# Convolution stage of the fused attention and 3x3 convolution kernel: one buffer per transformed plane, reordered high and low halves, and a new scratch layout with the kept strips in the attention buffers

A Trainium2 kernel in raw Bass, reviewed for correctness before it was run.

## The reference

~~~python
import numpy as np
import jax
import jax.numpy as jnp
def _softmax(x, axis=-1):
    return jax.nn.softmax(x, axis=axis)
def _gelu(x):
    return jax.nn.gelu(x, approximate=True)
def _silu(x):
    return jax.nn.silu(x)
def _sigmoid(x):
    return jax.nn.sigmoid(x)
def _layernorm(x, axis=-1, eps=1e-05):
    m = jnp.mean(x, axis=axis, keepdims=True)
    v = jnp.var(x, axis=axis, keepdims=True)
    return (x - m) / jnp.sqrt(v + eps)
def _scatter_add(tgt, idx, src, axis=0):
    return tgt.at[idx].add(src)
def _segment_sum(src, seg, n):
    return jax.ops.segment_sum(src, seg, n)
kernel_name = 'mk_conv_preact_d2_conv_nchw256_r2_909901'
def setup_inputs(seed: int=0):
    np.random.seed(seed)
    _w = jnp.asarray
    def _rec_inputs():
        import jax
        import jax.numpy as jnp
        _gk = jax.random.key(seed)
        x = -0.000125 + 0.9999 * jax.random.normal(jax.random.fold_in(_gk, 1), (2, 128, 128, 128), jnp.float32)
        return x
    x = _rec_inputs()
    def _L0_conv_setup():
        import jax, jax.numpy as jnp
        import numpy as np
        DIM = 128
        NUM_HEADS = 16
        WS = 8
        key = jax.random.key(seed)
        ks = jax.random.split(key, 6)
        B, C, H, W = (2, DIM, 128, 128)
        std = 1.0 / np.sqrt(C)
        x = jax.random.normal(ks[0], (B, C, H, W), dtype=jnp.float32)
        ac_w = jax.random.normal(ks[1], (C,), dtype=jnp.float32) * std
        ac_b = jax.random.normal(ks[2], (C,), dtype=jnp.float32) * 0.01
        qkv_w = jax.random.normal(ks[3], (3 * C, C), dtype=jnp.float32) * std
        proj_w = jax.random.normal(ks[4], (C, C), dtype=jnp.float32) * std
        proj_b = jax.random.normal(ks[5], (C,), dtype=jnp.float32) * 0.01
        return {'x': x, 'ac_w': ac_w, 'ac_b': ac_b, 'qkv_w': qkv_w, 'proj_w': proj_w, 'proj_b': proj_b}
    _L0_conv_all = _L0_conv_setup()
    _L0_conv_in = {k: v for k, v in _L0_conv_all.items() if k in ('ac_w', 'ac_b', 'qkv_w', 'proj_w', 'proj_b')}
    del _L0_conv_all
    def _L1_conv_setup():
        import jax, jax.numpy as jnp
        import numpy as np
        key = jax.random.key(seed)
        k1, k2, k3 = jax.random.split(key, 3)
        B, C, H, Wd = (16, 128, 56, 56)
        inp = jax.random.normal(k1, (B, C, H, Wd), dtype=jnp.float32)
        W = jax.random.normal(k2, (C, C, 3, 3), dtype=jnp.float32) / np.sqrt(C * 9)
        bias = jax.random.uniform(k3, (C, 1, 1), dtype=jnp.float32)
        return {'inp': inp, 'W': W, 'bias': bias}
    _L1_conv_all = _L1_conv_setup()
    _L1_conv_in = {k: v for k, v in _L1_conv_all.items() if k in ('W', 'bias')}
    del _L1_conv_all
    return {'x': x, 'L0_conv_ac_w': _L0_conv_in['ac_w'], 'L0_conv_ac_b': _L0_conv_in['ac_b'], 'L0_conv_qkv_w': _L0_conv_in['qkv_w'], 'L0_conv_proj_w': _L0_conv_in['proj_w'], 'L0_conv_proj_b': _L0_conv_in['proj_b'], 'L1_conv_W': _L1_conv_in['W'], 'L1_conv_bias': _L1_conv_in['bias']}
def reference(x, L0_conv_ac_w, L0_conv_ac_b, L0_conv_qkv_w, L0_conv_proj_w, L0_conv_proj_b, L1_conv_W, L1_conv_bias):
    import jax
    import jax.numpy as jnp
    def _L0_conv_ref(x, ac_w, ac_b, qkv_w, proj_w, proj_b):
        import jax, jax.numpy as jnp
        import numpy as np
        DIM = 128
        NUM_HEADS = 16
        WS = 8
        B, C, H, W = x.shape
        N = NUM_HEADS
        hd = C // N
        ws = WS
        scale = hd ** (-0.5)
        nh, nw = (H // ws, W // ws)
        g = (x * ac_w[None, :, None, None] + ac_b[None, :, None, None]) * x
        g = jnp.clip(g, 0.0, 6.0)
        qkv = jnp.einsum('bchw,dc->bdhw', g, qkv_w)
        qkv = qkv.reshape(B, 3, N, hd, nh, ws, nw, ws)
        qkv = qkv.transpose(1, 0, 4, 6, 2, 5, 7, 3).reshape(3, B * nh * nw, N, ws * ws, hd)
        q, k, v = (qkv[0], qkv[1], qkv[2])
        attn = jnp.einsum('wnqd,wnkd->wnqk', q, k) * scale
        attn = jax.nn.softmax(attn, axis=-1)
        o = jnp.einsum('wnqk,wnkd->wnqd', attn, v)
        o = o.reshape(B, nh, nw, N, ws, ws, hd)
        o = o.transpose(0, 3, 6, 1, 4, 2, 5).reshape(B, C, H, W)
        out = jnp.einsum('bchw,dc->bdhw', o, proj_w) + proj_b[None, :, None, None]
        return out
    def _L1_conv_ref(inp, W, bias):
        import jax, jax.numpy as jnp
        import numpy as np
        out = jax.lax.conv_general_dilated(inp, W, window_strides=(1, 1), padding=((1, 1), (1, 1)), dimension_numbers=('NCHW', 'OIHW', 'NCHW'))
        return out + bias[None]
    def _gn(v, G=32, eps=1e-05):
        B_, C_, H_, W_ = v.shape
        g = v.reshape(B_, G, C_ // G, H_, W_)
        m = jnp.mean(g, axis=(2, 3, 4), keepdims=True)
        s = jnp.var(g, axis=(2, 3, 4), keepdims=True)
        return ((g - m) / jnp.sqrt(s + eps)).reshape(v.shape)
    def _ln_c(v, eps=1e-06):
        m = jnp.mean(v, axis=1, keepdims=True)
        s = jnp.var(v, axis=1, keepdims=True)
        return (v - m) / jnp.sqrt(s + eps)
    def _ln_t(v, eps=1e-05):
        m = jnp.mean(v, axis=-1, keepdims=True)
        s = jnp.var(v, axis=-1, keepdims=True)
        return (v - m) / jnp.sqrt(s + eps)
    def _to_tokens(v):
        B_, C_, H_, W_ = v.shape
        return v.reshape(B_, C_, H_ * W_).transpose(0, 2, 1)
    def _from_tokens(t, like):
        B_, C_, H_, W_ = like.shape
        return t.transpose(0, 2, 1).reshape(B_, C_, H_, W_)
    x = x + _L0_conv_ref(_gn(x), L0_conv_ac_w, L0_conv_ac_b, L0_conv_qkv_w, L0_conv_proj_w, L0_conv_proj_b)
    x = x + _L1_conv_ref(_gn(x), L1_conv_W, L1_conv_bias)
    return x
_drawn_inputs = setup_inputs
def setup_inputs(seed=0):
    import zlib
    import numpy as np
    out = dict(_drawn_inputs(seed))
    spreads = {}
    factors = {'L0_conv_ac_b': 40.345, 'L0_conv_proj_b': 5.661}
    for name, (base, spread) in spreads.items():
        noise = np.random.default_rng([zlib.crc32(name.encode()), seed]).standard_normal(out[name].shape)
        drawn = base * np.exp(spread * noise) if base else spread * noise
        out[name] = jnp.asarray(drawn.astype(out[name].dtype))
    for name, factor in factors.items():
        out[name] = (out[name] * factor).astype(out[name].dtype)
    return out
~~~

## The kernel before

This version passed the check below.

Parts that the change does not touch are left out, as marked.

~~~python
from contextlib import ExitStack
import concourse.bass as bass
from concourse import mybir
F32 = mybir.dt.float32
F16 = mybir.dt.float16
ALU = mybir.AluOpType
ACT = mybir.ActivationFunctionType
AX = mybir.AxisListType
P = 128
BATCH = 2
C = 128
SIDE = 128
PIX = SIDE * SIDE
HEADS, HD, WS = 16, 8, 8
WIN = WS * WS
GROUPS, GC = 32, 4
EPS = 1e-5
UW = 8
UT = UW * WIN
UCOL = UW * WS
ACROSS = SIDE // UCOL
UNITS = PIX // UT
HG, HJ = 4, 4
PAIRS = UW // 2
PARTS = 3
ROWS = HJ * HD * PARTS
MROWS = 2 * HJ
HP = HEADS // 2
VC = 4 * HD
BUFS = 3
G_MAX = 6.0
PAIR_MAX = 4096.0
QKV_SCALE = PAIR_MAX / (G_MAX * C)
CONV_SCALE = 256.0
TINY = 1e-12
CROWS = 8
CUNITS = SIDE // CROWS
HALO = CROWS + 2
WIDE = SIDE + 2
TAPS = 9
PLANES = 4
ROW_TAPS = 3
MATS = PLANES * ROW_TAPS
PAIRED = SIDE // 2
LOADS = 8
AHEAD = 4
def build(nc, x, ac_w, ac_b, qkv_w, proj_w, proj_b, conv_w, conv_b, out):
    stackd = nc.dram_tensor("stack_scratch", [BUFS, 2, P, PARTS, UT], F16, kind="Internal").ap()
    maxd = nc.dram_tensor("max_scratch", [BUFS, PAIRS * HEADS, 2, P], F16, kind="Internal").ap()
    zerod = nc.dram_tensor("zero_scratch", [MROWS, HG, UT], F16, kind="Internal").ap()
    ctx = ExitStack()
    with ctx:
        def sb(name, shape, dt=F32):
            return ctx.enter_context(nc.sbuf_tensor(name, shape, dt))
        img = sb("img", [P, SIDE, SIDE])
        q_stack = sb("q_stack", [P, BUFS, HG, UT], F16)
        k_stack = sb("k_stack", [P, BUFS, HG, HJ, UT], F16)
        v_ext = sb("v_ext", [P, BUFS, UW, HP, VC])
        g_hi = sb("g_hi", [P, BUFS, UW, 2, WIN], F16)
        g_lo = sb("g_lo", [P, BUFS, UW, 2, WIN], F16)
        w_hi = sb("w_hi", [P, 3, P], F16)
        w_lo = sb("w_lo", [P, 3, P], F16)
        pw = sb("pw", [P, 2, P])
        c_hi = sb("c_hi", [P, MATS, P], F16)
        c_lo = sb("c_lo", [P, MATS, P], F16)
        ident = sb("ident", [P, P])
        share = sb("share", [P, P])
        vecs = sb("vecs", [P, 4])
        st = sb("st", [P, UNITS, 6])
        sc = sb("sc", [P, 24])
        cf = sb("cf", [P, 12])
        am = sb("am", [P, 8])
        ws = sb("ws", [P, 8])
        m_all = sb("m_all", [P, 2, HG, PAIRS, HJ])
        m_pair = sb("m_pair", [PAIRS * HEADS, 2, P], F16)
        work = sb("work", [P, 9236])
        def part(at, n):
            return work[:, at:at + n]
        aff = part(0, 512)
        gpre = part(512, 512)
        g32 = part(1024, 512)
        qk = part(1536, 1024).bitcast(F16).rearrange("p (s t) -> p s t", s=4)
        probs = part(2580, 2 * 512).rearrange("p (s t) -> p s t", s=2)
        sums = [part(3604, 512), part(4116, 512)]
        guess = [part(4628, 512), part(5140, 512)]
        recip = [part(5652, 512), part(6164, 512)]
        res = part(6676, 512)
        o_n = part(7188, 1024).rearrange("p (w a q) -> p w a q", w=UW, a=2)
        cx = part(0, HALO * WIDE).rearrange("p (r c) -> p r c", r=HALO)
        plane = [part(1300 + i * 640, 640).rearrange("p (r c) -> p r c", r=HALO) for i in range(2)]
        x_hi = part(2580, 1280).bitcast(F16).rearrange("p (i r c) -> p i r c", i=PLANES, r=HALO)
        x_lo = part(3860, 1280).bitcast(F16).rearrange("p (i r c) -> p i r c", i=PLANES, r=HALO)
        c_out = [part(5140 + i * 1024, 1024).rearrange("p (r c) -> p r c", r=CROWS) for i in range(2)]
        kept = [part(7188 + i * 1024, 1024).rearrange("p (r c) -> p r c", r=CROWS) for i in range(2)]
        raw_qkv = part(0, 384).rearrange("p (t c) -> p t c", t=3)
        raw_proj = part(384, 256).rearrange("p (a c r) -> p a c r", a=2, c=4)
        raw_conv = part(640, C * TAPS).rearrange("p (i k) -> p i k", k=TAPS)
        mixed = part(1792, 2 * ROW_TAPS * C).rearrange("p (m k i) -> p m k i", m=2, k=ROW_TAPS)
        outer = part(2560, ROW_TAPS * C).rearrange("p (k i) -> p k i", k=ROW_TAPS)
        middle = part(2944, ROW_TAPS * C).rearrange("p (k i) -> p k i", k=ROW_TAPS)
        ones = work[0:2, 3328:3328 + P]
        ps = ctx.enter_context(nc.psum_tensor("ps", [P, 8, 512], F32))
        S_B, ST_B, PV_B, GA, GB = 0, 2, 4, 6, 7
        NORM = 0
        m4 = sb("m4", [P, HJ])
        names = {}
        def sem(name, per=1):
            s = ctx.enter_context(nc.semaphore(name))
            names[name] = (s, per)
            return s
        aff_done = sem("aff_done"); gpre_done = sem("gpre_done"); g32_done = sem("g32_done")
        g_hi_done = sem("g_hi_done", 2); g_lo_done = sem("g_lo_done", 2)
        q_done = sem("q_done"); k_done = sem("k_done"); v_done = sem("v_done", 2)
        q_hi_done = sem("q_hi_done"); q_lo_done = sem("q_lo_done")
        k_hi_done = sem("k_hi_done"); k_lo_done = sem("k_lo_done")
        v_out = sem("v_out", 4)
        qk_sent = sem("qk_sent", 32); stack_in = sem("stack_in", 96)
# ... lines 118 to 124 left out
        bn_done = sem("bn_done")
        cx_done = sem("cx_done"); even_planes = sem("even_planes", 2); odd_planes = sem("odd_planes", 2)
        x_hi_done = sem("x_hi_done", PLANES); x_lo_done = sem("x_lo_done", PLANES)
        conv_done = sem("conv_done", PLANES); m0_out = sem("m0_out"); m1_out = sem("m1_out"); m2_out = sem("m2_out", 2)
        m3_out = sem("m3_out"); cadd_done = sem("cadd_done")
        out_done = sem("out_done", 16); next_in = sem("next_in", 16); nbn_done = sem("nbn_done")
        settled = sem("settled")
# ... lines 132 to 137 left out
        COUNTED = [n for n in names if n not in (
            "settled zeros_out w_in kept_done pool_set pe_step act_step dve_step coef_ready pads_zero "
            "amax_done diag_done scaled_done aggr_done gmean_done dev_done gvar_done var_done root_done".split()) and not n.startswith("x_in")]
        def after(eng, s, unit, k=None):
            name = next(n for n, (h, _) in names.items() if h is s)
# ... lines 143 to 151 left out
        def iterations(eng, b, one, late=None):
# ... lines 153 to 156 left out
            for i in range(-4, first):
                if i == -2 and late:
                    late()
                one(i, i % BUFS, active(i))
# ... lines 161 to 165 left out
        def conv_units(eng, b, one):
            one(0, 0, True, False)
            one(1, 1, False, False)
            with eng.Fori(0, (CUNITS - 4) // 2) as t:
                one(t * 2 + 2, 0, False, False)
                one(t * 2 + 3, 1, False, False)
            for t in range(CUNITS - 2, CUNITS):
                one(t, t % 2, False, t == CUNITS - 1)
        def key_major(row, by_window=False):
            if by_window:
                return row.rearrange("p (w k) -> p k w", w=UW)
            return row.rearrange("p (k w) -> p k w", w=UW)
        def peeled(i, k):
            return isinstance(i, int) and i == k
        def before_last(t):
            return 1 if peeled(t, CUNITS - 2) else 0
        def column(buf, s):
            return buf[:, :, s:s + SIDE - 1:2]
        def outputs(buf, s):
            return buf.rearrange("p r (c e) -> p (r c) e", e=2)[:, :, s]
        def v_heads(bank, parity):
            rows = slice(64 * parity, 64 * parity + 64)
            return ps[rows, bank, :].rearrange("p (w h e d) -> p w h e d", w=4, e=2, d=HD)[:, :, :, parity, :]
        A_SLOPE, A_OFF, A_MEAN, C_SLOPE, C_OFF = 0, 1, 2, 3, 4
        S_QKV, S_CONV, R_QKV, R_CONV, R_EXP, R_RES, R_MINUS = 0, 1, 2, 3, 4, 5, 6
        @block.sync
        def _(sp):
# ... lines 193 to 207 left out
            sp.wait_ge(act_step, 9)
            for b in range(BATCH):
                def one(i, m, on):
                    n = i + b * UNITS
# ... lines 212 to 238 left out
                iterations(sp, b, one)
                def store(t, par):
                    n = t + b * CUNITS
                    after(sp, cadd_done, n)
                    after(sp, out_done, n - 1)
                    sp.dma_start(out[b, :, bass.ds(t * CROWS, CROWS), :], c_out[par][:, :, :]).then_inc(out_done, 16)
                def conv_one(t, par, top, bottom):
                    n = t + b * CUNITS
                    def refill(s, event):
                        sp.dma_start(img[:, bass.ds(s * CROWS, CROWS), :],
                                     x[b + 1, :, bass.ds(s * CROWS, CROWS), :]).then_inc(event, 16)
                    if b + 1 < BATCH and peeled(t, CUNITS - 2):
                        after(sp, cx_done, n + 1)
                        sp.wait_ge(kept_done, 2)
                        for e in range(2):
                            refill(t + e, x_in[e])
                    if not top:
                        store(t - 1, 1 - par)
                    if b + 1 < BATCH and not top and not bottom:
                        after(sp, cx_done, n)
                        after(sp, next_in, t - 2)
                        refill(t - 1, next_in)
                    if bottom:
                        store(t, par)
                conv_units(sp, b, conv_one)
            after(sp, out_done, BATCH * CUNITS - 1)
        @block.gpsimd
        def _(pool):
# ... lines 267 to 307 left out
            for b in range(BATCH):
                def one(i, m, on):
# ... lines 310 to 316 left out
                    if "H" in on:
                        after(pool, g_hi_done, n + 3)
                        for e in range(2):
                            g.tensor_tensor(g_lo[:, m, :, e, :], g32.rearrange("p (w q) -> p w q", w=UW),
                                            g_hi[:, m, :, e, :], ALU.subtract).then_inc(g_lo_done, 1)
                    if "D" in on:
                        nearness(n, 0)
                    if "R" in on:
                        row, col = pixels(i - 1)
                        here = img[:, bass.ds(row, WS), bass.ds(col, UCOL)]
                        after(pool, res_done, n - 1)
                        g.tensor_tensor(here, here, res.rearrange("p (r c) -> p r c", r=WS), ALU.add).then_inc(x1_done, 1)
                def last_unit():
                    residual(CUNITS - 1, b * CUNITS - 1, 1, kept[1])
                iterations(pool, b, one, late=last_unit if b else None)
                def residual(t, n, par, strip=None):
                    after(pool, m3_out, n)
                    after(pool, m2_out, n)
                    x1 = img[:, bass.ds(t * CROWS, CROWS), :] if strip is None else strip[:, :, :]
                    g.tensor_tensor(c_out[par][:, :, :], c_out[par][:, :, :], x1, ALU.add).then_inc(cadd_done, 1)
                def conv_one(t, par, top, bottom):
                    n = t + b * CUNITS
                    more = b + 1 < BATCH
                    def odd_plane(k, t, n):
                        after(pool, cx_done, n)
                        after(pool, x_lo_done, n - 1 + k, PLANES - 2 * k)
                        if peeled(t, CUNITS - 1):
                            pool.wait_ge(pads_zero, 4 * b + 4)
                        a, c = ((1, 2), (1, 3))[k]
                        g.tensor_tensor(plane[1], column(cx, a), column(cx, c),
                                        (ALU.add, ALU.subtract)[k]).then_inc(odd_planes, 1)
                    if more and top:
                        after(pool, x1_done, (b + 1) * UNITS - 1)
                        after(pool, proj_done, (b + 1) * UNITS - 1)
                        for e in range(2):
                            r0 = (CUNITS - 2 + e) * CROWS
                            g.tensor_copy(kept[e][:, :, :], img[:, r0:r0 + CROWS, :]).then_inc(kept_done, 1)
                        pool.wait_ge(kept_done, 2)
                    if top:
                        pool.wait_ge(pads_zero, 4 * b + 3)
                        odd_plane(0, t, n)
                        odd_plane(1, t, n)
                    if not bottom:
                        odd_plane(0, t + 1, n + 1)
                    if not bottom:
                        odd_plane(1, t + 1, n + 1)
                    if not top:
                        residual(t - 1, n - 1, 1 - par, kept[0] if more and bottom else None)
                    if bottom and not more:
                        residual(t, n, par)
                conv_units(pool, b, conv_one)
        @block.scalar
        def _(act):
            a = nc.scalar
# ... lines 371 to 376 left out
            act.wait_ge(pe_step, 3)
            a.copy(w_hi[:, :, :], ps[:, 0, 0:3 * P].rearrange("p (t d) -> p t d", t=3)).then_inc(act_step, 1)
            act.wait_ge(pe_step, 4)
            a.copy(pw[:, :, :], ps[:, 1, 0:2 * P].rearrange("p (t d) -> p t d", t=2)).then_inc(act_step, 1)
            for j in range(MATS // 4):
                act.wait_ge(pe_step, 5 + j)
                a.copy(c_hi[:, 4 * j:4 * j + 4, :], ps[:, 2 + j, :].rearrange("p (t d) -> p t d", d=P)).then_inc(act_step, 1)
            act.wait_ge(pool_set, 12)
            for j in range(HJ):
                rows = k_stack[ROWS:ROWS + MROWS, :, :, j, :].rearrange("p m g t -> p (m g) t")
                a.activation(rows, rows, ACT.Identity, bias=m4[ROWS:ROWS + MROWS, j:j + 1]).then_inc(act_step, 1)
            for b in range(BATCH):
                root(2 * b)
                act.preload_act_table_set("natural_log_exp_and_others")
                def one(i, m, on):
# ... lines 392 to 402 left out
                    def v_copies(h):
                        mb = (m + 2) % BUFS
                        if peeled(i, -2) and b == 0 and h == 0:
                            act.wait_ge(pool_set, 16)
                        after(act, v_done, n + 2, h + 1)
                        after(act, pv_done, n + 2 - BUFS)
                        for parity in range(2):
                            a.copy(v_ext[64 * parity:64 * parity + 64, mb, 4 * h:4 * h + 4, :, HD * parity:HD * parity + HD],
                                   v_heads(GA + h, parity)).then_inc(v_out, 1)
                    if "B" in on:
                        after(act, q_done, n + 2)
                        after(act, qk_sent, n + 1)
                        a.copy(qk[:, 1, :], ps[:, GA, :]).then_inc(q_hi_done, 1)
                    if "R" in on:
                        guesses(n - 1, 1)
                    if "B" in on:
                        after(act, k_done, n + 2)
                        a.copy(key_major(qk[:, 2, :]), key_major(ps[:, GB, :], True)).then_inc(k_hi_done, 1)
                    if "D" in on:
                        exps(0)
                        exps(1)
                    if "B" in on:
                        v_copies(0)
                    if "D" in on:
                        exps(2)
                    if "H" in on:
                        after(act, g32_done, n + 3)
                        after(act, v_done, n)
                        for e in range(2):
                            a.copy(g_hi[:, m, :, e, :], g32.rearrange("p (w q) -> p w q", w=UW)).then_inc(g_hi_done, 1)
                    if "D" in on:
                        exps(3)
                    if "B" in on:
                        v_copies(1)
                    if "D" in on:
                        exps(4)
                    if "G" in on:
                        row, col = pixels(i + 4)
                        if peeled(i, -4):
                            act.wait_ge(coef_ready, 2 * b + 1)
                            after(act, x_lo_done, b * CUNITS - 1)
                        after(act, gpre_done, n + 3)
                        a.activation(aff.rearrange("p (r c) -> p r c", r=WS), img[:, bass.ds(row, WS), bass.ds(col, UCOL)],
                                     ACT.Identity, scale=cf[:, A_SLOPE:A_SLOPE + 1], bias=cf[:, A_OFF:A_OFF + 1]).then_inc(aff_done, 1)
                    if "D" in on:
                        exps(5)
                        exps(6)
                    if "C" in on:
                        after(act, mt_done, n + 1)
                        after(act, m_sent, n)
                        a.mul(m_pair[:, 0, :], ps[0:PAIRS * HEADS, GA, 0:P], 1.0 / PAIR_MAX).then_inc(m_hi_done, 1)
                    if "D" in on:
                        exps(7)
                        guesses(n, 0)
                    if "R" in on:
                        after(act, proj_done, n - 1)
                        after(act, x1_done, n - 2)
                        a.activation(res.rearrange("p (y n x) -> p n y x", y=WS, n=UW),
                                     ps[:, GB, :].rearrange("p (n y x) -> p n y x", y=WS, n=UW), ACT.Identity,
                                     scale=ws[:, R_RES:R_RES + 1], bias=vecs[:, 2:3]).then_inc(res_done, 1)
                iterations(act, b, one, late=(lambda: first_out(b * CUNITS - 1, 1)) if b else None)
                root(2 * b + 1)
                def first_out(n, par):
                    after(act, conv_done, n, 2)
                    after(act, out_done, n - 2)
                    a.activation(outputs(c_out[par], 1), ps[:, PLANES * par + 1, :], ACT.Identity,
                                 scale=ws[:, R_CONV:R_CONV + 1], bias=vecs[:, 3:4]).then_inc(m1_out, 1)
                def conv_one(t, par, top, bottom):
                    n = t + b * CUNITS
                    def normed(t, n, r0, r1):
                        after(act, even_planes, n - 1)
                        after(act, odd_planes, n - 1)
                        a.activation(cx[:, r0:r1, 1:1 + SIDE], img[:, bass.ds(t * CROWS - 1 + r0, r1 - r0), :],
                                     ACT.Identity, scale=cf[:, C_SLOPE:C_SLOPE + 1], bias=cf[:, C_OFF:C_OFF + 1]).then_inc(cx_done, 1)
                    def high(i, n):
                        after(act, (even_planes, odd_planes)[i % 2], n, i // 2 + 1)
                        after(act, conv_done, n - 1, i + 1)
                        a.copy(x_hi[:, i, :, :], plane[i % 2]).then_inc(x_hi_done, 1)
                    if top:
                        act.wait_ge(coef_ready, 2 * b + 2)
                        normed(t, n, 1, HALO)
                        for i in range(PLANES):
                            high(i, n)
                    if not bottom:
                        normed(t + 1, n + 1, 0, HALO - before_last(t))
                        high(0, n + 1)
                        high(1, n + 1)
                        first_out(n, par)
                        high(2, n + 1)
                        high(3, n + 1)
                    elif b + 1 == BATCH:
                        first_out(n, par)
                conv_units(act, b, conv_one)
        @block.vector
        def _(dve):
            v = nc.vector
            chain = [0]
            def link(ins):
                chain[0] += 1
                ins.then_inc(dve_step, 1)
                dve.wait_ge(dve_step, chain[0])
            dve.wait_ge(w_in, 16 * 8)
            v.tensor_reduce(am[:, 0:1], raw_qkv, AX.XY, ALU.max, apply_absolute_value=True).then_inc(amax_done, 1)
            v.tensor_reduce(am[:, 1:2], raw_conv, AX.XY, ALU.max, apply_absolute_value=True).then_inc(amax_done, 1)
            dve.wait_ge(pe_step, 1)
            link(v.tensor_reduce(am[0:2, 2:3], ps[0:2, 0, 0:P], AX.X, ALU.max))
            dve.wait_ge(pool_set, 7)
            v.tensor_scalar(am[0:2, 4:6], ident[0:2, 0:2], am[0:2, 2:3], None, ALU.mult).then_inc(diag_done, 1)
            dve.wait_ge(pe_step, 2)
            link(v.tensor_scalar(am[:, 6:8], ps[:, 0, 0:2], TINY, None, ALU.max))
            link(v.reciprocal(ws[:, 6:8], am[:, 6:8]))
            for col, src, f in ((S_QKV, ws[:, 6:7], QKV_SCALE), (S_CONV, ws[:, 7:8], CONV_SCALE),
                                (R_QKV, am[:, 6:7], 1.0 / QKV_SCALE), (R_CONV, am[:, 7:8], 1.0 / CONV_SCALE)):
                link(v.tensor_scalar(ws[:, col:col + 1], src, f, None, ALU.mult))
            link(v.tensor_scalar(ws[:, 5:6], ws[:, R_QKV:R_QKV + 1], HD ** -0.5, None, ALU.mult))
# ... lines 518 to 523 left out
            link(v.tensor_scalar(middle, taps[1], 0.5, None, ALU.mult))
            link(v.tensor_tensor(outer, taps[0], taps[2], ALU.add))
            for e, op in enumerate((ALU.add, ALU.subtract)):
                link(v.scalar_tensor_tensor(out=mixed[:, e, :, :], in0=outer, scalar=0.5, in1=middle, op0=ALU.mult, op1=op))
            v.tensor_copy(am[:, 3:4], am[:, 0:1]).then_inc(scaled_done, 1)
            flat = img[:, :, :].rearrange("p r c -> p (r c)")
            for i in range(UNITS):
                if i % 4 == 0 and i <= 12:
                    if i == 0:
                        hi, lo, src = w_hi[:, :, :], w_lo[:, :, :], ps[:, 0, 0:3 * P]
                        dve.wait_ge(act_step, 1)
                    else:
                        j = i // 4 - 1
                        hi, lo, src = c_hi[:, 4 * j:4 * j + 4, :], c_lo[:, 4 * j:4 * j + 4, :], ps[:, 2 + j, :]
                        dve.wait_ge(act_step, 3 + j)
                    link(v.tensor_tensor(lo, src.rearrange("p (t d) -> p t d", d=P), hi, ALU.subtract))
                dve.wait_ge(x_in[i * LOADS // UNITS], 16)
                stats = v.bn_stats(st[:, i, :], flat[:, i * UT:(i + 1) * UT])
            link(stats)
            def norm(k):
# ... lines 544 to 548 left out
                link(v.tensor_copy(gm, ps[:, NORM, 0:1]))
                link(v.tensor_tensor(t0, mean, gm, ALU.subtract))
                link(v.tensor_tensor(t1, t0, t0, ALU.mult))
                v.tensor_tensor(dev, t1, var, ALU.add).then_inc(dev_done, 1)
                dve.wait_ge(gvar_done, k + 1)
                v.tensor_scalar(gv, ps[:, NORM, 1:2], EPS, None, ALU.add).then_inc(var_done, 1)
                dve.wait_ge(root_done, k + 1)
                link(v.reciprocal(r, root))
                link(v.tensor_tensor(t0, r, r, ALU.mult))
                link(v.tensor_tensor(t1, t0, gv, ALU.mult))
                link(v.tensor_scalar(t0, t1, -0.5, 1.5, ALU.mult, ALU.add))
                link(v.tensor_tensor(t1, r, t0, ALU.mult))
                link(v.tensor_copy(r, t1))
                return gm, r, t0, t1
            for b in range(BATCH):
                gm, r, t0, t1 = norm(2 * b)
                link(v.tensor_tensor(t0, r, vecs[:, 0:1], ALU.mult))
                link(v.tensor_tensor(t1, t0, gm, ALU.mult))
                link(v.tensor_tensor(sc[:, 9:10], vecs[:, 1:2], t1, ALU.subtract))
                link(v.tensor_tensor(cf[:, A_SLOPE:A_SLOPE + 1], t0, r, ALU.mult))
                link(v.tensor_tensor(cf[:, A_OFF:A_OFF + 1], sc[:, 9:10], r, ALU.mult))
                v.tensor_copy(cf[:, A_MEAN:A_MEAN + 1], gm).then_inc(coef_ready, 1)
                dve.wait_ge(coef_ready, 2 * b + 1)
                def one(i, m, on):
# ... lines 573 to 578 left out
                    def divide(d, h):
                        after(dve, near_done, d, h + 1)
                        v.scalar_tensor_tensor(out=recip[h], in0=recip[h], scalar=-2.0, in1=guess[h],
                                               op0=ALU.add, op1=ALU.mult).then_inc(recip_done, 1)
                        after(dve, recip_done, d, h + 1)
                        after(dve, proj_done, d - 1)
# ... lines 585 to 587 left out
                    def row_max(p):
                        for h in range(2):
                            after(dve, s_done, n + 1, 2 * p + h + 1)
                            if p == 0 and h == 0:
                                after(dve, mt_done, n)
                            v.tensor_reduce(m_all[:, 0, 2 * h:2 * h + 2, p, :],
                                            ps[:, S_B + h, :].rearrange("p (g j k) -> p g j k", g=2, k=WIN), AX.X,
                                            ALU.max).then_inc(max_done, 1)
                    if peeled(i, 0) and b:
                        after(dve, out_done, b * CUNITS - 1)
                    if "R" in on:
                        sum_rows(n - 1, 1)
                    if "B" in on:
                        after(dve, q_hi_done, n + 2)
                        v.tensor_tensor(qk[:, 0, :], ps[:, GA, :], qk[:, 1, :], ALU.subtract).then_inc(q_lo_done, 1)
                    if "R" in on:
                        divide(n - 1, 0)
                    if "C" in on:
                        row_max(0)
                    if "B" in on:
                        after(dve, k_hi_done, n + 2)
                        v.tensor_tensor(key_major(qk[:, 3, :]), key_major(ps[:, GB, :], True), key_major(qk[:, 2, :]),
                                        ALU.subtract).then_inc(k_lo_done, 1)
                    if "C" in on:
                        row_max(1)
# ... lines 613 to 619 left out
                    if "C" in on:
                        after(dve, m_hi_done, n + 1)
                        v.scalar_tensor_tensor(out=m_pair[:, 1, :], in0=ps[0:PAIRS * HEADS, GA, 0:P], scalar=1.0 / PAIR_MAX,
                                               in1=m_pair[:, 0, :], op0=ALU.mult, op1=ALU.subtract).then_inc(m_lo_done, 1)
                    if "X" in on:
                        row, col = pixels(i - 2)
# ... lines 626 to 628 left out
                    if "G" in on:
# ... lines 630 to 632 left out
                        v.scalar_tensor_tensor(out=gpre.rearrange("p (r c) -> p r c", r=WS),
                                               in0=img[:, bass.ds(row, WS), bass.ds(col, UCOL)],
                                               scalar=cf[:, A_MEAN:A_MEAN + 1],
                                               in1=aff.rearrange("p (r c) -> p r c", r=WS),
                                               op0=ALU.subtract, op1=ALU.mult).then_inc(gpre_done, 1)
                        after(dve, gpre_done, n + 4)
                        after(dve, g_lo_done, n + 3)
                        v.tensor_scalar(g32.rearrange("p (n y x) -> p y n x", n=UW, y=WS),
                                        gpre.rearrange("p (y n x) -> p y n x", y=WS, n=UW),
                                        0.0, G_MAX, ALU.max, ALU.min).then_inc(g32_done, 1)
                iterations(dve, b, one, late=(lambda: outputs_of(b * CUNITS - 1, 1)) if b else None)
                after(dve, bn_done, (b + 1) * UNITS - 1)
                gm, r, t0, t1 = norm(2 * b + 1)
                link(v.tensor_copy(cf[:, C_SLOPE:C_SLOPE + 1], r))
                link(v.tensor_tensor(t0, gm, r, ALU.mult))
                v.tensor_scalar(cf[:, C_OFF:C_OFF + 1], t0, -1.0, None, ALU.mult).then_inc(coef_ready, 1)
                dve.wait_ge(coef_ready, 2 * b + 2)
                for side in (0, WIDE - 1):
                    v.memset(cx[:, :, side:side + 1], 0.0).then_inc(pads_zero, 1)
                v.memset(cx[:, 0, 1:1 + SIDE], 0.0).then_inc(pads_zero, 1)
                dve.wait_ge(pads_zero, 4 * b + 3)
                sums_of = ((0, 0, 1, R_CONV, m0_out), (2, 0, 0, R_CONV, m2_out), (2, 1, 1, R_MINUS, m2_out),
                           (3, 1, 1, R_MINUS, m3_out))
                def outputs_of(n, par, steps=(0, 1, 2, 3)):
                    for step in steps:
                        m, to, old, col, event = sums_of[step]
                        after(dve, (m1_out, m0_out, m0_out, m2_out)[step], n)
                        after(dve, conv_done, n, m + 1)
                        v.scalar_tensor_tensor(out=outputs(c_out[par], to), in0=ps[:, PLANES * par + m, :],
                                               scalar=ws[:, col:col + 1], in1=outputs(c_out[par], old),
                                               op0=ALU.mult, op1=ALU.add).then_inc(event, 1)
                def conv_one(t, par, top, bottom):
                    n = t + b * CUNITS
                    def even_plane(k, t, n):
                        after(dve, cx_done, n)
                        after(dve, x_lo_done, n - 1 + k, PLANES - 1 - 2 * k)
                        if peeled(t, CUNITS - 1) and k == 0:
                            after(dve, odd_planes, n - 1)
                            after(dve, even_planes, n - 1)
                            v.memset(cx[:, HALO - 1, 1:1 + SIDE], 0.0).then_inc(pads_zero, 1)
                            dve.wait_ge(pads_zero, 4 * b + 4)
                        a, c = ((0, 2), (2, 1))[k]
                        v.tensor_tensor(plane[0], column(cx, a), column(cx, c), ALU.subtract).then_inc(even_planes, 1)
                    def low(i, n):
                        after(dve, x_hi_done, n, i + 1)
                        v.tensor_tensor(x_lo[:, i, :, :], plane[i % 2], x_hi[:, i, :, :], ALU.subtract).then_inc(x_lo_done, 1)
                    more = b + 1 < BATCH
                    if top:
                        even_plane(0, t, n)
                        low(0, n)
                        even_plane(1, t, n)
                        for i in range(1, PLANES):
                            low(i, n)
                    if not bottom:
                        even_plane(0, t + 1, n + 1)
                    if not top:
                        outputs_of(n - 1, 1 - par, (0, 1))
                    if not bottom:
                        low(0, n + 1)
                        even_plane(1, t + 1, n + 1)
                    if not top:
                        outputs_of(n - 1, 1 - par, (2,))
                    if not bottom:
                        low(1, n + 1)
                    if not top:
                        outputs_of(n - 1, 1 - par, (3,))
                    if not bottom:
                        low(2, n + 1)
                    if more and not top and not peeled(t, 1):
                        for u in range(3 if bottom else 1):
                            strip_stats(t - 2 + u)
                    if not bottom:
                        low(3, n + 1)
                    elif not more:
                        outputs_of(n, par)
                def strip_stats(s):
                    if isinstance(s, int) and s >= CUNITS - 2:
                        dve.wait_ge(x_in[s - (CUNITS - 2)], 32)
                    else:
                        after(dve, next_in, s)
                    for half in range(2):
                        stats = v.bn_stats(st[:, bass.ds(s * 2 + half, 1), :].rearrange("p a s -> p (a s)"),
                                          img[:, bass.ds(s * CROWS + half * 4, 4), :])
                    stats.then_inc(nbn_done, 1)
                conv_units(dve, b, conv_one)
                if b + 1 < BATCH:
                    after(dve, nbn_done, CUNITS - 1)
        @block.tensor
        def _(pe):
            t_ = nc.tensor
            pe.wait_ge(pool_set, 11)
            pe.wait_ge(amax_done, 2)
            t_.transpose(ps[0:2, 0, 0:P], am[:, 0:2], ident[:, :]).then_inc(pe_step, 1)
            pe.wait_ge(diag_done, 1)
            t_.matmul(ps[:, 0, 0:2], ones[:, :], am[0:2, 4:6], start=True, stop=True).then_inc(pe_step, 1)
            pe.wait_ge(scaled_done, 1)
            for k in range(3):
# ... lines 730 to 752 left out
            norm_variance(0)
            for b in range(BATCH):
                def one(i, m, on):
                    n = i + b * UNITS
                    def project(which, bank, event):
                        mb = (m + 2) % BUFS
                        three(ps[:, bank, :], w_hi[:, which, :], w_lo[:, which, :],
                              g_hi[:, mb, :, 0, :], g_lo[:, mb, :, 0, :]).then_inc(event, 1)
                    def v_rows(h):
                        mb = (m + 2) % BUFS
# ... lines 763 to 767 left out
                        for w in range(4 * h, 4 * h + 4):
                            twice = [g[:, mb, w, :, :].rearrange("p e q -> p (e q)") for g in (g_hi, g_lo)]
                            o = ps[:, bank, (w % 4) * P:(w % 4 + 1) * P]
                            mm = three(o, twice[0], twice[1], w_hi[:, 2, :], w_lo[:, 2, :])
                        mm.then_inc(v_done, 1)
                    def keys(buf, g, j0, j1, w):
                        return k_stack[:, buf, g, j0:j1, :].rearrange("p j (k n) -> p (j k) n", n=UW)[:, :, w]
                    def scores(p):
                        mb = (m + 1) % BUFS
# ... lines 777 to 811 left out
                    if "B" in on:
# ... lines 813 to 815 left out
                        after(pe, v_out, n + 1)
                        if peeled(i, -2) and b:
                            after(pe, m3_out, b * CUNITS - 1)
                        project(0, GA, q_done)
                    if "C" in on:
# ... lines 821 to 869 left out
                norm_variance(2 * b + 1)
                def conv_one(t, par, top, bottom):
                    n = t + b * CUNITS
                    for i in range(PLANES):
                        bank = PLANES * par + i
                        after(pe, x_lo_done, n, i + 1)
                        after(pe, (m0_out, m1_out, m2_out, m3_out)[i], n - 2)
                        if bottom and b + 1 < BATCH and i >= 2:
                            after(pe, m3_out, n - 1)
                            (norm_mean, norm_variance)[i - 2](2 * b + 2)
                        for k in range(ROW_TAPS):
                            q = i * ROW_TAPS + k
                            mm = three(ps[:, bank, :], c_hi[:, q, :], c_lo[:, q, :],
                                       x_hi[:, i, k:k + CROWS, :], x_lo[:, i, k:k + CROWS, :],
                                       first=(k == 0), last=(k == ROW_TAPS - 1))
                        mm.then_inc(conv_done, 1)
                conv_units(pe, b, conv_one)
_INS = ["x", "L0_conv_ac_w", "L0_conv_ac_b", "L0_conv_qkv_w", "L0_conv_proj_w", "L0_conv_proj_b",
        "L1_conv_W", "L1_conv_bias"]
_OUT = ((2, 128, 128, 128), "float32")
def kernel(**inputs):
# ... lines 891 to 896 left out
    for name in _INS:
        a = _np.ascontiguousarray(inputs[name])
        arrays[f"in_{name}_dram"] = a
        args.append(nc.dram_tensor(f"in_{name}_dram", a.shape, _mybir.dt.from_np(a.dtype), kind="ExternalInput").ap())
    shape, dtype = _OUT
    args.append(nc.dram_tensor("out_0_dram", shape, _mybir.dt.from_np(_np.dtype(dtype)), kind="ExternalOutput").ap())
# ... lines 903 to 906 left out
~~~

## The change

The change gives each of the four transformed planes its own fp32 buffer, where planes of equal parity used to share one. The plane builders on DVE and GpSimd then wait only for their own plane's low half of the previous unit. The fourth plane's high and low halves move into the following trip, so the next unit's normalisation and planes can start earlier. To pay for the space, the two strips kept for the late residuals move into slots 1 and 2 of `g_hi` and `g_lo`, and `work` shrinks from 9236 to 8468 columns.

~~~diff
--- before.py
+++ after.py
@@ -72,9 +72,9 @@
         am = sb("am", [P, 8])
         ws = sb("ws", [P, 8])
         m_all = sb("m_all", [P, 2, HG, PAIRS, HJ])
         m_pair = sb("m_pair", [PAIRS * HEADS, 2, P], F16)
-        work = sb("work", [P, 9236])
+        work = sb("work", [P, 8468])
         def part(at, n):
             return work[:, at:at + n]
         aff = part(0, 512)
         gpre = part(512, 512)
@@ -86,13 +86,14 @@
         recip = [part(5652, 512), part(6164, 512)]
         res = part(6676, 512)
         o_n = part(7188, 1024).rearrange("p (w a q) -> p w a q", w=UW, a=2)
         cx = part(0, HALO * WIDE).rearrange("p (r c) -> p r c", r=HALO)
-        plane = [part(1300 + i * 640, 640).rearrange("p (r c) -> p r c", r=HALO) for i in range(2)]
-        x_hi = part(2580, 1280).bitcast(F16).rearrange("p (i r c) -> p i r c", i=PLANES, r=HALO)
-        x_lo = part(3860, 1280).bitcast(F16).rearrange("p (i r c) -> p i r c", i=PLANES, r=HALO)
-        c_out = [part(5140 + i * 1024, 1024).rearrange("p (r c) -> p r c", r=CROWS) for i in range(2)]
-        kept = [part(7188 + i * 1024, 1024).rearrange("p (r c) -> p r c", r=CROWS) for i in range(2)]
+        plane = [part(1300 + i * 640, 640).rearrange("p (r c) -> p r c", r=HALO) for i in range(PLANES)]
+        x_hi = part(3860, 1280).bitcast(F16).rearrange("p (i r c) -> p i r c", i=PLANES, r=HALO)
+        x_lo = part(5140, 1280).bitcast(F16).rearrange("p (i r c) -> p i r c", i=PLANES, r=HALO)
+        c_out = [part(6420 + i * 1024, 1024).rearrange("p (r c) -> p r c", r=CROWS) for i in range(2)]
+        kept = [buf[:, 1:3, :, :, :].bitcast(F32).rearrange("p m w e q -> p (m w e q)").rearrange(
+            "p (r c) -> p r c", r=CROWS) for buf in (g_hi, g_lo)]
         raw_qkv = part(0, 384).rearrange("p (t c) -> p t c", t=3)
         raw_proj = part(384, 256).rearrange("p (a c r) -> p a c r", a=2, c=4)
         raw_conv = part(640, C * TAPS).rearrange("p (i k) -> p i k", k=TAPS)
         mixed = part(1792, 2 * ROW_TAPS * C).rearrange("p (m k i) -> p m k i", m=2, k=ROW_TAPS)
@@ -338,14 +339,13 @@
                     n = t + b * CUNITS
                     more = b + 1 < BATCH
                     def odd_plane(k, t, n):
                         after(pool, cx_done, n)
-                        after(pool, x_lo_done, n - 1 + k, PLANES - 2 * k)
+                        after(pool, x_lo_done, n - 1, 2 * k + 2)
                         if peeled(t, CUNITS - 1):
                             pool.wait_ge(pads_zero, 4 * b + 4)
-                        a, c = ((1, 2), (1, 3))[k]
-                        g.tensor_tensor(plane[1], column(cx, a), column(cx, c),
-                                        (ALU.add, ALU.subtract)[k]).then_inc(odd_planes, 1)
+                        c, op = ((2, ALU.add), (3, ALU.subtract))[k]
+                        g.tensor_tensor(plane[2 * k + 1], column(cx, 1), column(cx, c), op).then_inc(odd_planes, 1)
                     if more and top:
                         after(pool, x1_done, (b + 1) * UNITS - 1)
                         after(pool, proj_done, (b + 1) * UNITS - 1)
                         for e in range(2):
@@ -427,8 +427,10 @@
                         exps(2)
                     if "H" in on:
                         after(act, g32_done, n + 3)
                         after(act, v_done, n)
+                        if peeled(i, -2) and b:
+                            after(act, cadd_done, b * CUNITS - 1)
                         for e in range(2):
                             a.copy(g_hi[:, m, :, e, :], g32.rearrange("p (w q) -> p w q", w=UW)).then_inc(g_hi_done, 1)
                     if "D" in on:
                         exps(3)
@@ -476,23 +478,24 @@
                                      ACT.Identity, scale=cf[:, C_SLOPE:C_SLOPE + 1], bias=cf[:, C_OFF:C_OFF + 1]).then_inc(cx_done, 1)
                     def high(i, n):
                         after(act, (even_planes, odd_planes)[i % 2], n, i // 2 + 1)
                         after(act, conv_done, n - 1, i + 1)
-                        a.copy(x_hi[:, i, :, :], plane[i % 2]).then_inc(x_hi_done, 1)
+                        a.copy(x_hi[:, i, :, :], plane[i]).then_inc(x_hi_done, 1)
                     if top:
                         act.wait_ge(coef_ready, 2 * b + 2)
                         normed(t, n, 1, HALO)
-                        for i in range(PLANES):
+                        for i in range(PLANES - 1):
                             high(i, n)
                     if not bottom:
                         normed(t + 1, n + 1, 0, HALO - before_last(t))
+                    high(3, n)
+                    if not bottom:
                         high(0, n + 1)
                         high(1, n + 1)
+                    if not bottom or b + 1 == BATCH:
                         first_out(n, par)
+                    if not bottom:
                         high(2, n + 1)
-                        high(3, n + 1)
-                    elif b + 1 == BATCH:
-                        first_out(n, par)
                 conv_units(act, b, conv_one)
         @block.vector
         def _(dve):
             v = nc.vector
@@ -664,35 +667,36 @@
                 def conv_one(t, par, top, bottom):
                     n = t + b * CUNITS
                     def even_plane(k, t, n):
                         after(dve, cx_done, n)
-                        after(dve, x_lo_done, n - 1 + k, PLANES - 1 - 2 * k)
+                        after(dve, x_lo_done, n - 1, 2 * k + 1)
                         if peeled(t, CUNITS - 1) and k == 0:
                             after(dve, odd_planes, n - 1)
                             after(dve, even_planes, n - 1)
                             v.memset(cx[:, HALO - 1, 1:1 + SIDE], 0.0).then_inc(pads_zero, 1)
                             dve.wait_ge(pads_zero, 4 * b + 4)
                         a, c = ((0, 2), (2, 1))[k]
-                        v.tensor_tensor(plane[0], column(cx, a), column(cx, c), ALU.subtract).then_inc(even_planes, 1)
+                        v.tensor_tensor(plane[2 * k], column(cx, a), column(cx, c), ALU.subtract).then_inc(even_planes, 1)
                     def low(i, n):
                         after(dve, x_hi_done, n, i + 1)
-                        v.tensor_tensor(x_lo[:, i, :, :], plane[i % 2], x_hi[:, i, :, :], ALU.subtract).then_inc(x_lo_done, 1)
+                        v.tensor_tensor(x_lo[:, i, :, :], plane[i], x_hi[:, i, :, :], ALU.subtract).then_inc(x_lo_done, 1)
                     more = b + 1 < BATCH
                     if top:
                         even_plane(0, t, n)
-                        low(0, n)
                         even_plane(1, t, n)
-                        for i in range(1, PLANES):
+                        for i in range(PLANES - 1):
                             low(i, n)
                     if not bottom:
                         even_plane(0, t + 1, n + 1)
+                    low(3, n)
+                    if not bottom:
+                        even_plane(1, t + 1, n + 1)
                     if not top:
-                        outputs_of(n - 1, 1 - par, (0, 1))
+                        outputs_of(n - 1, 1 - par, (0,))
                     if not bottom:
                         low(0, n + 1)
-                        even_plane(1, t + 1, n + 1)
                     if not top:
-                        outputs_of(n - 1, 1 - par, (2,))
+                        outputs_of(n - 1, 1 - par, (1, 2))
                     if not bottom:
                         low(1, n + 1)
                     if not top:
                         outputs_of(n - 1, 1 - par, (3,))
@@ -700,11 +704,9 @@
                         low(2, n + 1)
                     if more and not top and not peeled(t, 1):
                         for u in range(3 if bottom else 1):
                             strip_stats(t - 2 + u)
-                    if not bottom:
-                        low(3, n + 1)
-                    elif not more:
+                    if bottom and not more:
                         outputs_of(n, par)
                 def strip_stats(s):
                     if isinstance(s, int) and s >= CUNITS - 2:
                         dve.wait_ge(x_in[s - (CUNITS - 2)], 32)
~~~

## The check

The check is the build for the chip, then a run in the instruction-level simulator with its race detector on. The run must end, and the outputs must be finite and agree with the reference within bounds. The ways it can end:

A. it passes
B. a data race: two accesses to the same memory (SBUF, PSUM or DRAM) that nothing orders, a PSUM bank conflict among them
C. a semaphore race: a wait that different increments can meet, or an increment or clear that is not ordered with a wait and can change what the wait sees
D. deadlock or hang: instructions wait on each other for ever, whether the build finds the cycle, the simulator stops, or the run times out
E. NaN or inf turns up in an output or on the way
F. wrong values: finite, but they differ from the reference by more than the check allows
G. a read of memory that was never written or still holds another tile's data, or an access out of bounds
H. the build refuses the kernel: no space, an operand or instruction that the hardware rules do not allow, or a check of the builder such as low-precision accumulation
I. the chip stops the program with an error

## The review, before the run

**Layout.** The conv regions are `cx` 0–1300, `plane` 1300–3860, `x_hi` 3860–5140, `x_lo` 5140–6420, `c_out` 6420–7444 and 7444–8468. They are disjoint and end exactly at the new width; `o_n` ends at 8212. `kept` takes 2·8·2·64 = 2048 fp16, which is 1024 fp32 and matches 8×128. The slice is contiguous and 4-byte aligned.

**Kept strips going in (image 0).** GpSimd copies after `proj_done` of unit 31. PE's reads of `g_hi` and `g_lo` for q, k and v lie upstream of that projection. PE had waited for GpSimd's `g_lo` writes, so those are covered too. Safe.

**Kept strips going out (least trusted place).** `m = i % BUFS` gives slot 0 at i=-3, slot 1 at i=-2 and slot 2 at i=-1. The first overwrite is therefore ACT's copy at i=-2, behind `after(act, cadd_done, b * CUNITS - 1)`, a wait for 16. Fifteen residuals come from trips 1–15 and one from `last_unit`. GpSimd's `g_lo` write waits for `g_hi_done`, so it follows too.

Could this wait hang? `last_unit` needs `m2_out` and `m3_out` of unit 15 from DVE's late call. That call needs `first_out`, which ACT issues before its i=-2 body, and PE's unit 15. None of these needs ACT's second `g_hi` copy. SP's `store(15)` waits on the same residual, and ACT's earlier i=-2 work needs no SP transfer of the new image. No cycle.

**Aliases with attention, entering conv.** `c_out` now covers `o_n`, `res` and part of `recip[1]`. `first_out` waits for `conv_done`, which lies behind `coef_ready`, `bn_done`, `x1_done`, `res_done` and `proj_done`. `plane[2]` and `plane[3]` cover `probs` and part of `sums[0]`; their writers wait for `cx_done`, behind the same chain.

**Aliases, leaving conv.**
- `aff`, `g32`, `qk` and `probs` overlay only `cx` and the planes. ACT's wait on `x_lo_done` of unit 15 at i=-4 proves every plane consumed.
- `sums`, `guess`, `recip` and `o_n` overlay `plane[3]`, `x_hi`, `x_lo` and `c_out`. DVE waits for all `conv_done` in its late call and for `out_done` at i=0, before the D stage starts. The visible users follow from it; `sum_rows` and `guesses` are not shown in full.
- `res` follows `proj_done`, hence `o_n`.

**Plane reuse.** Even plane k writes `plane[2*k]` after 4(n-1)+2k+1 low halves. Odd plane k writes `plane[2*k+1]` after 4(n-1)+2k+2. Each count includes exactly the low half that last read the buffer, and `low` itself waits for the matching `high`.

**Order of increments.** The high and low streams are 0,1,2 of unit 0, then 3(n), 0,1,2(n+1) on each trip, and 3(15) at the bottom. They stay in index order with four per unit, so `x_hi_done` and `x_lo_done` keep their meaning. PE's waits still name the right plane.

**Cycles in the steady trip.** `normed(t+1)` needs both odd planes of n. The second needs low 3 of n-1, issued by DVE on the previous trip. DVE's low 3 of n needs ACT's `high(3, n)`, which follows `normed(t+1)` and needs the odd planes of n, as `normed(t+1)` does, and `conv_done` of n-1. `high(2, n+1)` stands behind `first_out(n)`, which needs `out_done` n-2; its DVE and GpSimd work belongs to trip t-1. No cycle.

**Last trips.** The zeroing of row 9 waits for both kinds of plane of unit 14 and for `cx_done` of 15. GpSimd waits for `pads_zero` 4b+4. At the bottom of image 0, PE's norm work before planes 2 and 3 needs DVE past unit 14's outputs; low 3 of unit 15 precedes those and does not need unit 15's matmuls.

**Output sums.** Step 1 still waits for `m0_out` and step 3 for both `m2_out`, so inserting `low(0)` after step 0 breaks nothing. PSUM banks and their release waits are unchanged.

**x_hi and x_lo reuse.** `high` waits for `conv_done` n-1 of the same plane, and `low` inherits that.

**Numerics.** Same formulas and dtypes; plane operands (0-2, 1+2, 2-1, 1-3) are unchanged.

Chances: A 88%, B 5%, C 1%, D 2%, E 0.5%, F 1.5%, G 0.5%, H 1%, I 0.5%.

Forecast: A

## The result

The version passed the check.

## Which parts matter

Each of these was run through the same check:

- the change without its part at lines 342 to 431 (from `after(pool, x_lo_done, n - 1 + k, PLANES - 2 * k)`) of the kernel before: failed with a data race ("RaceCondition: Single-core race (core 0) / WRITE(g_lo) without proper synchronization with prior op READ(g_lo) which is Pool instruction #233, but this WRITE is only synchronized with Pool instructions through #232. / Prior Instruction I-1572 :  PL TensorTensor wait:S[m2_out]>=40 out=[dt.float32@work_set+7444:[[8468, 128], [1, 1024]]] in=[dt.float32@work_set+7444:[[8468, 128], [1, 1024]], dt.float32@g_lo_set+512:[[1536, 128], [1, 1024]]] op=AluOpType.add  update:S[cadd_done]++1")
- the change without its part at lines 480 to 484 (from `a.copy(x_hi[:, i, :, :], plane[i % 2]).then_inc(x_hi_done, 1)`) of the kernel before: failed with a data race ("RaceCondition: Single-core race (core 0) / WRITE(work) without proper synchronization with prior op WRITE(work) which is Activation instruction #752, but this WRITE is only synchronized with Activation instructions through #748. / Prior Instruction I-2851 : ACT TensorCopy wait:S[conv_done]>=16 out=[dt.float16@work_set+9640:[[16936, 128], [1, 640]]] in=[dt.float32@work_set+1940:[[8468, 128], [1, 640]]]  update:S[x_hi_done]++1")
- the change without its part at lines 675 to 684 (from `v.tensor_tensor(plane[0], column(cx, a), column(cx, c), ALU.subtract).`) of the kernel before: failed with a data race ("RaceCondition: Single-core race (core 0) / WRITE(work) without proper synchronization with prior op READ(work) which is DVE instruction #735, but this WRITE is only synchronized with DVE instructions through #734. / Prior Instruction I-5058 : DVE TensorTensor wait:S[x_hi_done]>=17 out=[dt.float16@work_set+10280:[[16936, 128], [1, 640]]] in=[dt.float32@work_set+1300:[[8468, 128], [1, 640]], dt.float16@work_set+7720:[[16936, 128], [1, 640]]] op=AluOpType.subtract  update:S[x_lo_done]++1")

## Why

As far as the printed lines show, it holds because the first write by each buffer's new owner stands behind a wait that follows the old owner's last use. In all three runs with a part left out, the reported race has its missing order inside one engine, where program order did not satisfy the detector.

**Kept strips in `g_hi` and `g_lo`.** `kept[1]` is `g_lo` slots 1 and 2. Its last reader is the residual of `last_unit`, which GpSimd issues before its i=-2 body. The next write to slot 1 is GpSimd's own `g_lo` subtraction at i=-2, since -2 % 3 = 1.

The order runs through ACT: `after(act, cadd_done, b * CUNITS - 1)` precedes ACT's `g_hi` copies, and GpSimd waits with `after(pool, g_hi_done, n + 3)`. The same wait protects `kept[0]` in `g_hi`.

Without the part that holds this wait, the run failed with "WRITE(g_lo) without proper synchronization with prior op READ(g_lo)". The prior op reads `g_lo_set+512`, which is one slot of 1024 fp16 in, hence `kept[1]`. It updates `cadd_done`, so it is that residual. That part also holds the `odd_plane` lines, which this run therefore does not test alone.

**Fourth high half.** The top block now issues `high(i, n)` for `range(PLANES - 1)`, and each trip issues `high(3, n)` after it. Restoring `range(PLANES)` issues `high(3, 0)` twice. The part left out also holds the change from `plane[i % 2]` to `plane[i]` in `high`, and the printed input at 1940 is `plane[1]`, the old source.

The report names a write at fp16 offset 9640. That is 7720 + 3·640, so `x_hi[:, 3]`. It is ACT #752, and the later write is ordered only through #748. The top block issues `normed` and then four highs, which are five instructions: if #752 is `high(3)`, #748 is `normed`. The second copy waits for planes, and planes wait for `cx_done`, so `normed` is all it knows to be finished. The numbers fit. The extra increment of `x_hi_done` would also have let later waits on it pass one copy early; no run shows that effect.

**One buffer per plane.** `even_plane(k)` writes `plane[2 * k]` after `after(dve, x_lo_done, n - 1, 2 * k + 1)`, and that count ends with the low half that last read the buffer.

With both even planes in `plane[0]` again and the old top order, `low(0, n)` reads `plane[0]` and the next DVE instruction, `even_plane(1, n)`, rewrites it while its wait on `x_lo_done` reaches only unit n-1. The report matches: the prior read has output 10280, which is `x_lo[:, 0]`, and input at 1300, which is `plane[0]`. The write is ordered through #734, one instruction short of #735.

**Waits and order belong together.** The old wait `n - 1 + k, PLANES - 1 - 2 * k` gives, for k=1, the first low half of unit n. In the new top order `even_plane(1, n)` stands before `low(0, n)` on DVE. DVE would wait for an increment that it issues only afterwards, and would hang (not run).

**Layout.** `c_out` ends at 6420 + 2·1024 = 8468, the new width. The printed operands agree: `work_set+7444` is `c_out[1]`.

**Not settled.** No run isolates the `odd_plane` wait, the `even_plane` wait, the reordered output sums, the regions that attention shares with the larger plane area, or the new order on DVE. That they are sound rests on reading and on the whole version passing. `active`, `after`, `sum_rows` and `guesses` are partly or wholly left out above.

## On a chip

The pass says nothing about whether the earlier start of the next unit saves time. The Trainium skill's SBUF page says that a VectorE instruction with two SBUF inputs and a GpSimd instruction that reads SBUF shut each other out, and the even and odd plane builders are such a pair. Nothing shown measures this.

## The review in hindsight

The review was right. It named the kept strips as the least trusted place and closed them with the chain that the first run with a part left out shows to be needed: ACT's `cadd_done` wait, and "GpSimd's `g_lo` write waits for `g_hi_done`, so it follows too." Its check that high and low halves come in index order, four per unit, covers the repeated `high(3, 0)` that the second run's report points to.

One detail holds as a count of residuals but may not be the literal threshold. It called the wait on `cadd_done` "a wait for 16". The printed residual of unit 15 waits for `m2_out` at 40, where two increments for each of sixteen units make 32, so the counters appear to carry an offset of four units. The lines of `after` that would show this are left out above, and the ordering argument stands, because it rests on units and not on the literal.

It also did not say that several of these waits serve order within a single engine, which is what all three reports turned on.

## What to carry to other kernels

When a buffer moves into memory that another phase owns, find the first write of the next owner and the last read or write of the old one, on each engine that touches it, and check that waits or an explicit drain order them, on GpSimd, ACT and DVE even if both run on one engine. A wait on another engine can supply that order, so removing it can expose an instruction elsewhere. When one step of a software pipeline moves to another trip, check that the opening block no longer issues it, and change the buffer's owner, the issue order and the wait count together.
